# A change to a kernel

A Trainium2 kernel in raw Bass. Each change is traced through the code before it is run; then its result is given, and at the end why.

## The inputs

From the reference program:

~~~python
kernel_name = 'mk_cond_resid_d2_seqx_r8_2b165e'
~~~

The reference program's inputs, by name, type and shape:

~~~text
x: float32 [8, 256, 128]
cond_1024: float32 [8, 128]
L0_cond_weight: float32 [256, 256]
L0_cond_bias: float32 [256]
L1_cond_w_q: float32 [128, 128]
L1_cond_b_q: float32 [128]
L1_cond_w_k: float32 [128, 128]
L1_cond_b_k: float32 [128]
L1_cond_w_v: float32 [128, 128]
L1_cond_b_v: float32 [128]
L1_cond_w_o: float32 [128, 128]
L1_cond_b_o: float32 [128]
L1_cond_w_f1: float32 [128, 512]
L1_cond_b_f1: float32 [512]
L1_cond_w_f2: float32 [512, 128]
L1_cond_b_f2: float32 [128]
L1_cond_w_ada: float32 [128, 768]
L1_cond_b_ada: float32 [768]
~~~

## The kernel

This version passes the check below. Parts that the changes do not touch are left out, as marked.

~~~python
import math
from contextlib import ExitStack
import concourse.bass as bass
import numpy as np
from concourse import mybir
ALU = mybir.AluOpType
ACT = mybir.ActivationFunctionType
AX = mybir.AxisListType
F32 = mybir.dt.float32
F16 = mybir.dt.float16
I32 = mybir.dt.int32
P = 128
D = 128
# ... lines 14 to 19 stand in the diff
NH = 16
HD = D // NH
NI = 4
FF = 512
SW = 24
STACK = 32
VW = 32
VC = HD + 1
VP = 2 * VC
def _beta(a, b):
    return math.exp(math.lgamma(a) + math.lgamma(b) - math.lgamma(a + b))
MAXT = float(np.float32(1.0 - 1e-5))
M_CLIP = float(np.arctanh(np.float64(np.float32(1.0 - 1e-5))))
C_HEAD = _beta(HD / 2, 0.5) / _beta(D / 2, 0.5)
SCALE = 1.0 / math.sqrt(HD)
LN_EPS = 1e-6
EPS = 1e-7
ZS = 64.0
assert math.sqrt(NH) * M_CLIP / C_HEAD < M_CLIP
def batch_of(c, j, slot):
    return 2 * j + (slot ^ (c & 1))
def view(ap, *free):
# ... lines 42 to 51 stand in the diff
            uevac=63, usq=64, g=65, t2=68, clip2=67, gdot=68, gy=69, f1=71, gyevac=72, clip3=73, f2=76,
            f2sq=78, ffsq=80, fdot=79, norm3=83, fftanh=90, mob2=91, ffscale=96, out=97, add=98)
PSUM_USERS = ("ot0", "ot1", "oT", "wo", "uT", "g", "t2", "gy")
PSUM_TICKS = (TAIL["ot"][0], TAIL["ot"][1], TAIL["oT"], TAIL["wo"], TAIL["utrans"], TAIL["g"], TAIL["t2"],
              TAIL["gy"])
def tail_base(j):
    return LAST + 48 * (j + 1) + 4
END = tail_base(NJ - 1) + 120
USES = sorted((tail_base(j) + t, j, u) for j in range(NJ) for u, t in zip(PSUM_USERS, PSUM_TICKS))
TURN = {(j, u): n for n, (_, j, u) in enumerate(USES)}
def att_groups():
# ... lines 63 to 69 stand in the diff
    for b in range(NB):
        for i in range(NI):
            t = LAST + 24 * b + 6 * i
            out.append((2, b, i, (0, 1, 2, 3), 0, (3,), t))
            out.append((2, b, i, (0, 1), 1, (0, 1, 2, 3), t + 2))
            out.append((2, b, i, (2, 3), 1, (0, 1, 2, 3), t + 4))
    return out
def ugrnn_block_kernel(nc, x, cond, w0, b0, wq, bq, wk, bk, wv, bv, wo, bo, wf1, bf1, wf2, bf2, wada,
                       bada, out):
    ctx = ExitStack()
    with ctx:
        def sb(name, shape, dt=F32):
            return ctx.enter_context(nc.sbuf_tensor(name, shape, dt))
        def sem(name):
            return ctx.enter_context(nc.semaphore(name))
        ada_dram = nc.dram_tensor("ada_rows", [NB, 6 * D], F32, kind="Internal").ap()
        resid = sb("resid", [P, NT, D])
        state = sb("state", [P, (STEPS + 1) * SW + NB])
        xT = sb("xT", [P, STEPS * NB])
# ... lines 89 to 91 left out
        w0s = sb("w0s", [P, 2, D])
# ... lines 93 to 96 left out
        b0s = pr[0:1, 1, 0:2 * D].rearrange("p (a d) -> p a d", a=2)
        b0h = sb("b0h", [1, 2, 2, D], F16)
        onesh = sb("onesh", [1, 512], F16)
        ones = sb("ones", [1, P])
        identf = sb("identf", [P, P])
# ... lines 102 to 126 left out
        mv = sb("mv", [P, 2, NT, 2])
# ... lines 128 to 130 left out
        stat = sb("stat", [P, NS, NT])
# ... lines 132 to 144 left out
        V = sb("V", [P, NB, 2, NH, VP])
# ... lines 146 to 148 left out
            n = NC * D
            return flat[:, n * k:n * k + n].rearrange("p (c d) -> p c d", d=D)
        flat_y = yy.rearrange("p a n -> p (a n)")
        flat_w = tw.rearrange("p a j d -> p (a j d)")
        flat_e = early.rearrange("p a c d -> p (a c d)")
        def tail_buffer(n, flat, k):
            return [tiles_of(state, 2 * n), tiles_of(state, 2 * n + 1), tiles_of(flat, k),
                    tiles_of(flat, k + 1)]
        T_O = tail_buffer(0, xT, 0)
        T_OT = tail_buffer(1, xT, 2)
        T_M = tail_buffer(2, flat_y, 0)
        T_X = tail_buffer(3, flat_y, 2)
        T_F = tail_buffer(4, flat_w, 0)
        T_R = tail_buffer(5, flat_e, 0)
# ... lines 163 to 170 stand in the diff
                return 0, sbk[:, :]
            if part == 1:
                return 1 + g % 2, zb[:, 0, g % 2, :]
            return ((1, zb[:, 0, 0, :]), (2, zb[:, 0, 1, :]), (0, sbk[:, :]))[g % 3]
        def o_bank(part, b):
            return ob[:, :] if part < 2 else zb[:, 1, b % 2, :]
        def tail_bank(j, user):
            return (tb[:, 0, :], tb[:, 1, :], ob[:, :])[TURN[j, user] % 3]
        GROUPS = att_groups()
        load_scan, load_x0 = sem("load_scan"), sem("load_x0")
        load_x, load_rest = sem("load_x"), sem("load_rest")
# ... lines 182 to 188 stand in the diff
        gate_z, cand_z = sem("gate_z"), sem("cand_z")
        products = sem("products")
        step_in = sem("step_in")
        ada_ps, ada_sb, ada_dr, mod_in = sem("ada_ps"), sem("ada_sb"), sem("ada_dr"), sem("mod_in")
        w1T_ps, w1T_sb, gw_ps, gw_sb = sem("w1T_ps"), sem("w1T_sb"), sem("gw_ps"), sem("gw_sb")
        beta_ps, beta_sb = sem("beta_ps"), sem("beta_sb")
        bo_split = sem("bo_split")
        h_copied, h_transposed = sem("h_copied"), sem("h_transposed")
        dve_done, act_done, pool_done = sem("dve_done"), sem("act_done"), sem("pool_done")
        tok_moments, tok_norm, tok_a, tok_rho = sem("tok_moments"), sem("tok_norm"), sem("tok_a"), sem("tok_rho")
        tok_xn, tok_u, tok_u2, tok_usq, tok_clip = (sem("tok_xn"), sem("tok_u"), sem("tok_u2"),
                                                    sem("tok_usq"), sem("tok_clip"))
        tok_uT_ps, tok_uT = sem("tok_uT_ps"), sem("tok_uT")
        qkv_ps, qkv_copied, qkv_squared = sem("qkv_ps"), sem("qkv_copied"), sem("qkv_squared")
        qkv_reduced, factor_bits = sem("qkv_reduced"), sem("factor_bits")
        roots, factors = sem("roots"), sem("factors")
        qk_scaled, v_scaled, split_high, split_low = (sem("qk_scaled"), sem("v_scaled"),
                                                      sem("split_high"), sem("split_low"))
        stack_ps, q_stack, k_stack = sem("stack_ps"), sem("q_stack"), sem("k_stack")
        scores_ready, probs_ready, pv_done = sem("scores_ready"), sem("probs_ready"), sem("pv_done")
# ... lines 209 to 228 left out
        def tok_tiles(c):
            return slice(c, NT, NC)
# ... lines 231 to 234 left out
        def head_factors(eng, q, settled, fused):
# ... lines 236 to 238 left out
            for _ in range(3):
# ... lines 240 to 249 left out
        def q_cols(base, b, chunks):
            s = b % 2
            if len(chunks) == 1:
                c = chunks[0]
                return view(base[:, P * c + CH * (s ^ (c & 1)):P * c + CH * (s ^ (c & 1)) + 1],
                            [1, CH])
            first = base[:, CH * s:CH * s + 1]
            if len(chunks) == 2:
                return view(first, [CH * (3 - 2 * s), 2], [1, CH])
            return view(first, [2 * P, 2], [CH * (3 - 2 * s), 2], [1, CH])
        def at_ticks(now, start):
            while now[0] < start:
                yield
# ... lines 263 to 273 left out
        block = ctx.enter_context(nc.Block())
        def tile_dma(eng, dram, sbuf, c, slot, to_dram):
            par = c & 1
            d = bass.AP(dram.tensor, ((slot ^ par) * STEPS + CH * c) * D,
                        [[D, CH], [2 * STEPS * D, NJ], [1, D]])
            s = sbuf[CH * slot:CH * slot + CH, NJ * c:NJ * c + NJ, :]
# ... lines 280 to 283 left out
        def _(sp):
# ... lines 285 to 288 left out
            for c in range(1, NC):
                for slot in range(2):
                    tile_dma(sp, x, resid, c, slot, False).then_inc(load_x, 16)
# ... lines 292 to 308 left out
            for par in range(2):
                for slot in range(2):
                    sp.dma_start(mod[CH * slot:CH * slot + CH, par, :, :],
                                 bass.AP(ada_dram.tensor, (slot ^ par) * 6 * D,
                                         [[0, CH], [2 * 6 * D, NJ], [1, 6 * D]])).then_inc(mod_in, 16)
            for j in range(NJ):
                sp.wait_ge(res_ready, j + 1)
                for par in range(2):
                    for slot in range(2):
                        sp.dma_start(
                            bass.AP(out.tensor, (batch_of(par, j, slot) * STEPS + CH * par) * D,
                                    [[D, CH], [2 * CH * D, NC // 2], [1, D]]),
                            T_R[j][CH * slot:CH * slot + CH, par:NC:2, :])\
# ... lines 322 to 326 left out
        def _(pool):
            for slot in range(2):
                tile_dma(pool, x, resid, 0, slot, False).then_inc(load_x0, 16)
            done = [0]
            def settled(ins):
                done[0] += 1
                ins.then_inc(pool_done, 1)
                pool.wait_ge(pool_done, done[0])
            settled(pool.memset(identf[:, :], 0.0))
            pool.affine_select(out=identf[:, :], in_=identf[:, :], compare_op=ALU.not_equal, fill=1.0,
# ... lines 337 to 364 left out
            def ln_rho(k, sel, tag, wait):
                rho, off = st("rho" + tag, sel), st("off" + tag, sel)
                pool.wait_ge(*wait)
                settled(pool.tensor_tensor(rho, st("va" + tag, sel), neg_half[:, 0:rho.free_size()],
                                           ALU.pow))
                settled(times(off, mv[:, k, sel, 0], rho))
                return pool.tensor_scalar(off, off, -1.0, None, ALU.mult)
            def pool_xn(dst, src, tag, col):
                return pool.tensor_scalar(dst, src, st("rho" + tag, col), st("off" + tag, col),
                                          ALU.mult, ALU.add)
            def tokens(now):
                pool.wait_ge(mod_in, 64)
                for c in range(NC):
                    base, sel = tok_base(c), tok_tiles(c)
                    yield from at_ticks(now, base + TOK["norm"])
                    ln_norm(0, sel, "1", tok_norm, (tok_moments, c + 1))
                    yield from at_ticks(now, base + TOK["rho"])
                    ln_rho(0, sel, "1", (tok_a, c + 1)).then_inc(tok_rho, 1)
                    pool.wait_ge(tok_rho, c + 1)
                    yield from at_ticks(now, base + TOK["xn"])
                    if c:
                        pool.wait_ge(tok_uT_ps, c)
                    for j in range(2):
                        i = pool_xn(tu[:, j, :], resid[:, NJ * c + j, :], "1", tok_tile(c, j))
# ... lines 389 to 392 left out
                    yield from at_ticks(now, base + TOK["clip"])
                    pool.wait_ge(tok_usq, c + 1)
                    clip_factor(st("uclip1", sel), st("usq1", sel)).then_inc(tok_clip, 1)
                    for q in range(2):
                        yield from at_ticks(now, base + TOK["factor"][q])
# ... lines 398 to 400 left out
                        yield from at_ticks(now, base + TOK["values"][q])
                        pool.wait_ge(factors, 2 * c + q + 1)
                        for j in (2 * q, 2 * q + 1):
                            for slot in range(2):
                                pp = slice(CH * slot, CH * slot + CH)
# ... lines 406 to 411 left out
                            i.then_inc(v_scaled, 1)
                            pool.wait_ge(v_scaled, NJ * c + j + 1)
            def tail(j):
                def work(now):
                    sel, base, T = pair_tiles(j), tail_base(j), TAIL
                    def vector_norms(clip, sq, msq, n, rn):
                        settled(clip_factor(clip, sq))
                        settled(times(n, msq, clip))
                        settled(times(n, n, clip))
# ... lines 421 to 423 left out
                    yield from at_ticks(now, base + T["norm"])
# ... lines 425 to 433 left out
                    yield from at_ticks(now, base + T["xn"])
# ... lines 435 to 450 left out
                    pool.tensor_tensor(T_R[j], T_R[j], view(resid[:, j, 0:1], [NJ * D, NC], [1, D]),
                                       ALU.add).then_inc(res_ready, 1)
                return work
            tails = [tail(j) for j in range(NJ)]
            run(lambda t: None, [tokens, *tails])
        @block.tensor
        def _(pe):
            def transpose(dst, src, ident):
                k = src.ap[0][1]
                return pe.transpose(dst, src, ident[0:k, 0:k])
            def x_transposes(c):
                if c == 0:
                    pe.wait_ge(load_x0, 32)
                else:
# ... lines 465 to 480 stand in the diff
                                  start=False, stop=False, skip_group_check=True)
                        yield
            pe.wait_ge(load_scan, 64)
# ... lines 484 to 495 stand in the diff
            def step(t):
                pe.wait_ge(hi_ready, t + 1)
                for k in (1, 0):
                    for half in range(2):
                        z_part(prod_hi, half, k, t)
                pe.wait_ge(lo_ready, t + 1)
# ... lines 502 to 509 stand in the diff
                        pe.matmul(tb[0:NB, h, 128 * q:128 * q + 128], condT[:, :], wada_s[:, cols],
                                  start=(q == 0), stop=False, skip_group_check=True)
                        i = pe.matmul(tb[0:NB, h, 128 * q:128 * q + 128], ones[:, 0:NB],
                                      badar[:, cols], start=False, stop=True,
                                      skip_group_check=True)
# ... lines 515 to 529 stand in the diff
                                  start=(k == 0), stop=(k == 3))
                    yield
                for k in range(4):
                    i = pe.matmul(ob[0:1, 0:2 * D + 1], ffw[:, k, 2 * D:2 * D + 1], ffw[:, k, :],
# ... lines 534 to 540 stand in the diff
                for c in range(2, NC):
                    yield from at_ticks(now, CH * (c - 1) + 4)
                    yield from x_part(c)
            def tokens(now):
                pe.wait_ge(consts16, 1)
                for c in range(NC):
                    base = tok_base(c)
                    yield from at_ticks(now, base + TOK["transpose"])
                    if c == 0:
                        pe.wait_ge(ada_sb, 1)
                    else:
                        pe.wait_ge(q_stack, NT // NC * c)
                        pe.wait_ge(k_stack, NT // NC * c)
                    pe.wait_ge(h_copied, c + 1)
                    for j in range(NJ):
                        i = transpose(tb[:, 0, D * j:D * j + D], tus[:, j, :], identf)
                    i.then_inc(h_transposed, 1)
                    yield from at_ticks(now, base + TOK["utrans"])
                    pe.wait_ge(tok_u, c + 1)
                    pe.wait_ge(tok_u2, c + 1)
                    for j in range(NJ):
                        i = transpose(tb[:, 1, D * j:D * j + D], tu[:, j, :], identf)
                    i.then_inc(tok_uT_ps, 1)
                    for j in range(NJ):
                        for n in range(2):
                            yield from at_ticks(now, base + TOK["qkv"] + 2 * j + n)
# ... lines 567 to 570 left out
                            i = pe.matmul(tb[:, j % 2, 192 * n:192 * n + 192], tuT[:, j, :],
                                          wqkv[:, 192 * n:192 * n + 192], start=(n == 0), stop=(n == 1),
                                          skip_group_check=True)
                        i.then_inc(qkv_ps, 1)
                    for j in range(NJ):
                        yield from at_ticks(now, base + TOK["stack"][j])
# ... lines 577 to 582 left out
                        bank = tb[:, j % 2, :].bitcast(F16)
# ... lines 584 to 589 left out
            def attention(now):
                last = {}
                started = set()
                def values(gs):
                    pe.wait_ge(probs_ready, gs[-1] + 1)
                    part, b, i, _, kb, chunks, _ = GROUPS[gs[0]]
                    nq = CH * len(chunks)
                    if i == 0 and (b, part) not in started:
                        started.add((b, part))
                        if part < 2:
                            if NB * part + b:
                                pe.wait_ge(o_saved, NB * part + b)
                            else:
                                pe.wait_ge(beta_sb, 1)
                        elif b >= 2:
# ... lines 605 to 612 stand in the diff
                        c0 += 192
                    for g in gs:
                        for n, hg in enumerate(GROUPS[g][3]):
                            hd = NI * hg + i
                            window = view(V[:, b, kb, hd, 0:1], [1, VP])
                            if i % 2:
                                window = view(V[:, b, kb, hd - 1, VC:VC + 1], [1, VP])
                            ins = pe.matmul(bank[VW * hg:VW * hg + VP, c0:c0 + nq], window,
                                            pr[:, g % 4, nq * n:nq * n + nq],
                                            start=(i == 0 and kb == 0), stop=False,
                                            skip_group_check=True)
                    ins.then_inc(pv_done, len(gs))
                def scores(g):
                    part, b, i, hgs, kb, chunks, _ = GROUPS[g]
                    nq = CH * len(chunks)
                    c_need = {0: 1, 1: 2, 2: 3}[part]
# ... lines 629 to 633 left out
                    elif part == 0:
                        pe.wait_ge(beta_sb, 1)
                    last[k] = g
                    for n, hg in enumerate(hgs):
                        rows = slice(STACK * i, STACK * i + STACK)
                        q = q_cols(QT[rows, b // 2, hg, :], b, chunks)
                        ins = pe.matmul(bank[:, nq * n:nq * n + nq], KT[rows, hg, b, kb, :], q,
                                        start=(n == 0), stop=(n == len(hgs) - 1),
                                        skip_group_check=True)
                    ins.then_inc(scores_ready, 1)
                pe.wait_ge(pool_init, 1)
                waiting = []
                def oldest():
                    n = 2 if GROUPS[waiting[0]][4] == 1 else 1
                    return n
                for g in range(len(GROUPS)):
# ... lines 650 to 655 stand in the diff
                        del waiting[:n]
                yield from at_ticks(now, GROUPS[-1][6] + 2)
                while waiting:
                    n = oldest()
                    values(waiting[:n])
                    del waiting[:n]
            def tail(j):
                def work(now):
                    base, T = tail_base(j), TAIL
                    def bank(user):
                        n = TURN[j, user] - 3
                        if n >= 0:
                            _, i, before = USES[n]
                            pe.wait_ge(*{"ot0": (o_ready, NC * i + 2), "ot1": (o_ready, NC * i + 4),
# ... lines 670 to 673 left out
                    def products(user, left, right):
                        b = bank(user)
                        for c in range(NC):
                            ins = pe.matmul(b[:, D * c:D * c + D], left[:, c, :], right,
                                            start=(c == 0), stop=True, skip_group_check=True)
                        return ins
                    def transposes(user, src):
                        b = bank(user)
                        for c in range(NC):
                            ins = transpose(b[:, D * c:D * c + D], src[:, c, :], identf)
                        return ins
                    for q in range(2):
                        yield from at_ticks(now, base + T["ot"][q])
                        if q == 0:
                            pe.wait_ge(o_saved, 2 * NB + 2 * (j + 1))
                            if j == 0:
                                pe.wait_ge(k_stack, NT)
                        b = bank(f"ot{q}")
                        for c in (2 * q, 2 * q + 1):
                            for i in range(2):
                                c0 = 2 * P * (c % 2) + P * i
                                ins = transpose(b[:, c0:c0 + P], O[:, j, i, P * c:P * c + P], identf)
# ... lines 696 to 703 left out
                    for half in range(2):
                        pe.matmul(b, onesh[:, 0:P], boh[:, half].rearrange("p c d -> p (c d)"),
                                  start=(half == 0), stop=False, skip_group_check=True)
                    for c in range(NC):
                        ins = pe.matmul(b[:, D * c:D * c + D], T_OT[j][:, c, :], wo_s[:, :], start=False,
                                        stop=True, skip_group_check=True)
                    ins.then_inc(wo_ps, 1)
                    yield from at_ticks(now, base + T["utrans"])
# ... lines 712 to 718 left out
                    for c in range(NC):
                        ins = pe.matmul(b[:, c:c + 1], T_OT[j][:, c, :], gw[:, 2 * D:2 * D + 1],
                                        start=(c == 0), stop=True, skip_group_check=True)
# ... lines 722 to 725 left out
            tails = [tail(j) for j in range(NJ)]
            run(step, [prepare, tokens, attention, *tails])
        @block.scalar
        def _(act):
            done = [0]
            def settled(ins):
                done[0] += 1
                ins.then_inc(act_done, 1)
                act.wait_ge(act_done, done[0])
            act.wait_ge(condT_ps, 1)
            act.activation(state[:, 0:NB], tb[:, 0, 0:NB], ACT.Copy, scale=2.0).then_inc(condT_sb, 1)
            act.activation(condT[:, :], tb[:, 0, 0:NB], ACT.Copy).then_inc(condT_sb, 1)
            def copy_xT(c):
                act.wait_ge(xT_ps, c + 1)
# ... lines 740 to 758 stand in the diff
                act.activation(ada[:, D:2 * D], ada[:, D:2 * D], ACT.Copy, bias=1.0)
# ... lines 760 to 777 stand in the diff
                for c in range(NC):
                    base, sel = tok_base(c), tok_tiles(c)
                    tiles = range(NJ * c, NJ * c + NJ)
                    yield from at_ticks(now, base + TOK["hcopy"])
                    act.wait_ge(step_in, 2 * CH * (c + 1) + (1 if c < NC - 1 else 0))
                    first = state[:, SW * (CH * c + 1) + batch_of(c, 0, 0):][:, 0:1]
                    act.activation(tus[:, :, :].rearrange("p j (s t) -> p j s t", s=2),
                                   view(first, [2, NJ], [batch_of(c, 0, 1) - batch_of(c, 0, 0), 2],
                                        [SW, CH]), ACT.Copy).then_inc(h_copied, 1)
                    yield from at_ticks(now, base + TOK["xn"])
                    act.wait_ge(tok_rho, c + 1)
                    act.wait_ge(tok_moments, c + 1)
                    if c:
                        act.wait_ge(tok_uT_ps, c)
                    for j in (2, 3):
                        i = act.activation(tu[:, j, :], resid[:, NJ * c + j, :], ACT.Identity,
                                           scale=st("rho1", tok_tile(c, j)),
                                           bias=st("off1", tok_tile(c, j)))
                    i.then_inc(tok_xn, 1)
                    yield from at_ticks(now, base + TOK["uevac"])
                    act.wait_ge(tok_uT_ps, c + 1)
                    act.activation(tuT[:, :, :], tb[:, 1, :].rearrange("p (j t) -> p j t", j=NJ),
                                   ACT.Copy).then_inc(tok_uT, 1)
                    for q in range(2):
                        yield from at_ticks(now, base + TOK["usq"] + q)
# ... lines 803 to 806 left out
                    for j in range(NJ):
                        n = NJ * c + j
                        yield from at_ticks(now, base + TOK["qsq"] + 2 * j)
# ... lines 810 to 814 left out
                    def high(j):
# ... lines 816 to 825 left out
                    def queries(j):
                        act.wait_ge(stack_ps, NJ * c + j + 1)
                        act.activation(QT[:, j, :, P * c:P * c + P],
                                       tb[:, j % 2, :].bitcast(F16)[:, 0:512]
                                       .rearrange("p (g t) -> p g t", g=4), ACT.Copy)\
                            .then_inc(q_stack, 1)
                    for piece, j in ((high, 0), (high, 1), (queries, 0), (queries, 1), (high, 2), (high, 3),
                                     (queries, 2), (queries, 3)):
                        yield from at_ticks(now, base + TOK[piece.__name__][j])
                        piece(j)
            def attention(now):
                for g, (part, b, i, hgs, kb, chunks, tick) in enumerate(GROUPS):
                    yield from at_ticks(now, tick + 1)
                    n = CH * len(chunks) * len(hgs)
# ... lines 840 to 842 left out
                    act.activation(pr[:, g % 4, 0:n], score_bank(g)[1][:, 0:n], ACT.Exp, scale=SCALE)\
                        .then_inc(probs_ready, 1)
            def tail(j):
                def work(now):
# ... lines 847 to 852 left out
                    def scaled(dst, src, name, ready):
                        for c in range(NC):
                            act.activation(dst[:, c, :], src[:, c, :], ACT.Copy,
                                           scale=st(name, tok_tile(c, j))).then_inc(ready, 1)
# ... lines 857 to 868 left out
                    act.activation(st("ath", sel), st("an", sel), ACT.Tanh).then_inc(att_th, 1)
# ... lines 870 to 872 left out
                    yield from at_ticks(now, base + T["xn"])
                    act.wait_ge(v_rho, j + 1)
                    for c in (2, 3):
                        i = act.activation(T_O[j][:, c, :], T_X[j][:, c, :], ACT.Identity,
                                           scale=st("rho2", tok_tile(c, j)),
                                           bias=st("off2", tok_tile(c, j)))
                    i.then_inc(v_xn2, 1)
                    yield from at_ticks(now, base + T["uevac"])
                    act.wait_ge(v_uT_ps, j + 1)
                    act.activation(T_OT[j], of_bank("uT"), ACT.Copy).then_inc(v_uT, 1)
                    yield from at_ticks(now, base + T["usq"])
# ... lines 884 to 893 left out
                    act.activation(st("fth", sel), st("fn", sel), ACT.Tanh).then_inc(ff_th, 1)
# ... lines 895 to 901 left out
        def _(dve):
# ... lines 903 to 905 left out
                ins.then_inc(dve_done, 1)
            def settle():
                dve.wait_ge(dve_done, done[0])
            def settled(ins):
                done_(ins)
                settle()
            dve.memset(ones[:, :], 1.0)
            dve.memset(onesh[:, :], 1.0)
            dve.wait_ge(load_scan, 64)
            for k, off in ((0, D), (1, 0)):
                s = ZS * (1.0, 0.5)[k]
                dve.tensor_scalar(w0s[:, k, :], w0x[:, off:off + D], s, None, ALU.mult)
                dve.tensor_scalar(whs[:, 0, k, :], w0h[:, off:off + D], s / 4, None, ALU.mult)
                dve.tensor_scalar(whs[:, 1, k, :], w0h[:, off:off + D], s / 2, None, ALU.mult)
# ... lines 920 to 928 stand in the diff
            settled(dve.tensor_scalar(prod[:, 0:NB], state[:, 0:NB], 2.0, None, ALU.mult))
            done_(dve.tensor_copy(prod_hi[:, :], prod[:, :]))
            settle()
            dve.tensor_tensor(prod_lo[:, :], prod[:, :], prod_hi[:, :], ALU.subtract)\
                .then_inc(lo_ready, 1)
            dve.wait_ge(w_split, 1)
            dve.memset(tmp[:, 0, 0, 0:1], 0.0).then_inc(hi_ready, 1)
            def step(t):
                r = state[:, SW * t:SW * t + 32]
                dve.wait_ge(step_in, 2 * t + 1)
                if t < STEPS - 1:
                    dve.scalar_tensor_tensor(prod_hi[:, :], r[:, 16:32], 1.0, r[:, 0:16], ALU.add,
                                             ALU.mult).then_inc(hi_ready, 1)
                dve.scalar_tensor_tensor(prod[:, :], r[:, 16:32], 1.0, r[:, 0:16], ALU.add,
                                         ALU.mult).then_inc(products, 1)
                dve.wait_ge(products, t + 1)
                if t < STEPS - 1:
                    dve.tensor_tensor(prod_lo[:, :], prod[:, :], prod_hi[:, :], ALU.subtract)\
                        .then_inc(lo_ready, 1)
# ... lines 948 to 955 stand in the diff
                yield
            def artanh(k, sel, tag, wait, ready, per_piece):
                c = st("cl" + tag, sel)
                size = c.free_size()
                om, op, w, ef, lo, hi_, z, d, zz, l = (tmp[:, k, i, 0:size] for i in range(10))
                eb, mb = itmp[:, k, 0, 0:size], itmp[:, k, 1, 0:size]
                r2, half = math.sqrt(2.0), 0.5 * math.log(2.0)
                n = 0
                dve.wait_ge(*wait)
                chain = (
                    (lambda: dve.tensor_scalar(om, c, -1.0, 1.0, ALU.mult, ALU.add), 0),
                    (lambda: dve.tensor_scalar(op, c, r2, r2, ALU.mult, ALU.add), 1),
                    (lambda: dve.reciprocal(om, om), 1),
                    (lambda: dve.tensor_tensor(w, op, om, ALU.mult), 1),
# ... lines 970 to 976 left out
                    (lambda: dve.tensor_scalar(ef, eb, -127.0, half, ALU.add, ALU.mult), 1),
                    (lambda: dve.tensor_tensor(z, lo, hi_, ALU.mult), 1),
                    (lambda: dve.tensor_tensor(d, c, z, ALU.subtract), 1),
# ... lines 980 to 1000 left out
            def tokens(now):
                for c in range(NC):
                    base, sel = tok_base(c), tok_tiles(c)
                    yield from at_ticks(now, base + TOK["resid"])
                    dve.wait_ge(h_transposed, c + 1)
                    dve.wait_ge(xT_ps, NC)
                    for q in range(2):
                        r = resid[:, NJ * c + 2 * q:NJ * c + 2 * q + 2, :]
                        done_(dve.scalar_tensor_tensor(
                            r, tb[:, 0, 256 * q:256 * q + 256].rearrange("p (j t) -> p j t", j=2), 0.5,
                            r, ALU.mult, ALU.add))
                        yield
                    yield from at_ticks(now, base + TOK["moments"])
                    settle()
                    for j in range(NJ):
                        done_(dve.bn_stats(bnst[:, j, :], resid[:, NJ * c + j, :]))
# ... lines 1017 to 1022 left out
                    yield from at_ticks(now, base + TOK["artanh"])
                    yield from artanh(0, sel, "1", (tok_norm, c + 1), tok_a, 3 if c < NC - 1 else 99)
                    yield from at_ticks(now, base + TOK["modulate"])
# ... lines 1026 to 1033 left out
                    for j in range(NJ):
                        n = NJ * c + j
                        yield from at_ticks(now, base + TOK["yevac"] + 2 * j)
                        dve.wait_ge(qkv_ps, n + 1)
                        if j == 0:
                            dve.wait_ge(tok_clip, c + 1)
                            if c:
                                dve.wait_ge(v_scaled, NJ * c)
                        dve.scalar_tensor_tensor(y[:, j, :], tb[:, j % 2, 0:3 * D],
                                                 st("uclip1", tok_tile(c, j)), bqkvb[:, :], ALU.mult,
                                                 ALU.add).then_inc(qkv_copied, 1)
                        if j:
                            yield from at_ticks(now, base + TOK["qreduce"] + 2 * (j - 1))
                            head_sums(c, j - 1)
                    yield from at_ticks(now, base + TOK["qreduce"] + 2 * (NJ - 1))
                    head_sums(c, NJ - 1)
                    def scale(j, _):
# ... lines 1051 to 1064 left out
                    def low(j, k):
                        n = NJ * c + j
                        dve.wait_ge(split_high, n + 1)
                        src = view(y[:, j, D * k:D * k + 1], [HD, NH], [0, 2], [1, HD])
                        q0 = view(qs[:, n % 2, k, 0, 0, 0:1], [4 * HD, NH], [(2, 1)[k] * HD, 2], [1, HD])
                        q1 = view(qs[:, n % 2, k, 0, (1, 2)[k], 0:1], [4 * HD, NH],
                                  [(2, 1)[k] * HD, 2], [1, HD])
                        ins = dve.tensor_tensor(q1, src, q0, ALU.subtract)
                        if k:
                            ins.then_inc(split_low, 1)
                    def keys(j, _):
                        dve.wait_ge(q_stack, NJ * c + j + 1)
                        other = 2 * P * (batch_of(c, j, 1) - batch_of(c, j, 0)) + CH
                        dst = view(KT[:, 0, batch_of(c, j, 0), c // 2, 0:1], [NB * 2 * P, 4],
                                   [other, 2], [1, CH])
# ... lines 1080 to 1087 stand in the diff
                            yield
                            piece(j, 1)
            def head_sums(c, j):
                n, q = NJ * c + j, j // 2
                dve.wait_ge(qkv_squared, n + 1)
                dve.tensor_reduce(hsum[:, q, 48 * (j % 2):48 * (j % 2) + 48],
                                  ysq[:, n % 2, :].rearrange("p (h d) -> p h d", d=HD), AX.X,
                                  ALU.add).then_inc(qkv_reduced, 1)
                if j % 2 == 0:
                    return
                dve.wait_ge(qkv_reduced, n + 1)
                done_(dve.tensor_reduce(hsum[:, q, NH2:NA2],
                                        hsum[:, q, 0:NH2].rearrange("p (a h) -> p a h", h=NH), AX.X,
                                        ALU.add))
                settle()
# ... lines 1103 to 1108 left out
            def attention(now):
                for g, (part, b, i, hgs, *_rest) in enumerate(GROUPS):
                    if i < NI - 1 or part == 2 and hgs != (2, 3):
                        continue
                    nxt = g + 1 if part < 2 else min(g + 3, len(GROUPS) - 1)
                    tick = GROUPS[nxt][6] if g + 1 < len(GROUPS) else GROUPS[g][6] + 2
# ... lines 1115 to 1117 left out
                    bank = o_bank(part, b)
                    if part < 2:
                        chunks = (0, 1) if part == 0 else (2,)
                        n = CH * len(chunks)
                        first = q_cols(O[:, j, 0, :], b, chunks)
                        dst = view(first, [NC * P, 2], *[list(d) for d in list(first.ap)[1:]])
                        src = view(bank[:, 0:1], [P, 2], [CH, len(chunks)], [1, CH])
                        if part == 1:
                            src = view(bank[:, 0:1], [P, 2], [1, CH])
                        dve.tensor_copy(dst, src).then_inc(o_saved, 1)
                    else:
                        if b == 0:
                            dve.wait_ge(o_saved, 2 * NB)
                        dst = view(O[:, j, 0, CH * s:CH * s + 1], [2 * P, 4], [CH * (3 - 2 * s), 2],
                                   [1, CH])
                        dve.tensor_tensor(dst, bank.rearrange("p (a c q) -> p a c q", a=4, c=2),
                                          dst, ALU.add).then_inc(o_saved, 1)
            def mobius(j, sel, pre, dots, x2s, clip):
# ... lines 1136 to 1140 left out
                done_(dve.tensor_tensor(tau, tau, clip, ALU.mult))
# ... lines 1142 to 1154 left out
                done_(dve.tensor_tensor(st(pre + "P", sel), al, den, ALU.mult))
                return dve.tensor_tensor(st(pre + "Q", sel), w, den, ALU.mult)
            def tail(j):
                def work(now):
# ... lines 1159 to 1171 left out
                    x1 = view(resid[:, j, 0:1], [NJ * D, NC], [1, D])
# ... lines 1173 to 1211 left out
                    yield from at_ticks(now, base + T["artanh"])
                    yield from artanh(1 + j, sel, "2", (v_norm, j + 1), v_a, 2 if j < NJ - 1 else 99)
                    yield from at_ticks(now, base + T["modulate"])
# ... lines 1215 to 1271 left out
def kernel(**inputs):
# ... lines 1273 to 1276 left out
    for name in _INS:
        a = np.ascontiguousarray(inputs[name])
        arrays[f"in_{name}_dram"] = a
        args.append(nc.dram_tensor(f"in_{name}_dram", a.shape, mybir.dt.from_np(a.dtype),
                                   kind="ExternalInput").ap())
    args.append(nc.dram_tensor("out_0_dram", (NB, STEPS, D), F32, kind="ExternalOutput").ap())
# ... lines 1283 to 1285 left out
~~~

## The check

Each version is built for the chip and then run in the instruction-level simulator with its race detector on. The run must end, and the outputs must be finite and agree with the reference within bounds. A version can fail by a data race, a semaphore race, a deadlock, NaN or inf, wrong values, a read of memory that it has not written, or a refusal by the build. The simulator fills memory that was never written with NaN and refuses most reads of bytes that still belong to an earlier tile.

## Change 1, to the kernel above

~~~diff
--- before.py
+++ after.py
@@ -14,6 +14,7 @@
 NB = 8
 STEPS = 256
 CH = 64
+FIRST = 16
 NC = STEPS // CH
 NJ = NB // 2
 NT = NC * NJ
@@ -42,10 +43,10 @@
     return bass.AP(ap.tensor, ap.offset, [list(ap.ap[0])] + [list(f) for f in free])
 def tok_base(c):
     return CH * (c + 1)
-TOK = dict(hcopy=0, transpose=1, resid=2, moments=4, norm=7, artanh=10, rho=16, xn=18, modulate=20,
-           utrans=22, uevac=23, usq=24, clip=25, qkv=26, yevac=28, qsq=29, qreduce=31, factor=(34, 41),
-           scale=(42, 43, 50, 51), high=(43, 44, 51, 52), low=(44, 46, 52, 54), stack=(46, 48, 54, 56),
-           queries=(47, 49, 55, 57), keys=(48, 52, 56, 58), values=(43, 52))
+TOK = dict(hcopy=0, transpose=1, resid=2, moments=4, norm=7, artanh=9, rho=16, xn=18, modulate=21,
+           utrans=23, uevac=24, usq=25, clip=26, qkv=26, yevac=28, qsq=29, qreduce=31, factor=(34, 39),
+           scale=(40, 41, 46, 47), high=(41, 42, 47, 48), low=(42, 44, 50, 52), stack=(44, 46, 52, 54),
+           queries=(45, 47, 53, 55), keys=(48, 49, 54, 56), values=(46, 51))
 LAST = STEPS + 54
 TAIL = dict(ot=(0, 2), o=(1, 3), oT=5, oevac=7, wo=8, m=14, wosq=15, asq=18, adot=15, norm=20, tanh=27,
             mob=28, ascale=33, x2=34, norm2=38, artanh=42, rho2=52, xn=55, modulate=58, utrans=61,
@@ -63,7 +64,8 @@
     out = []
     for b in range(NB):
         for i in range(NI):
-            out.append((0, b, i, (0, 1, 2, 3), 0, (0, 1), tok_base(1) + 60 + 2 * (NI * b + i)))
+            t = tok_base(1) + 51 + 2 * (NI * b + i)
+            out.append((0, b, i, (0, 1, 2, 3), 0, (0, 1), t if t < tok_base(2) + 26 else t + 8))
     for b in range(NB):
         for i in range(NI):
             out.append((1, b, i, (0, 1, 2, 3), 0, (2,), tok_base(2) + 60 + NI * b + i))
@@ -163,8 +165,14 @@
         scr_a = sb("scr_a", [P, 4, D])
         zb = ctx.enter_context(nc.psum_tensor("zb", [P, 2, 2, 512], F32))
         tb = ctx.enter_context(nc.psum_tensor("tb", [P, 2, 512], F32))
-        sbk = ctx.enter_context(nc.psum_tensor("sbk", [P, 512], F32))
-        ob = ctx.enter_context(nc.psum_tensor("ob", [P, 512], F32))
+        firsts = ctx.enter_context(nc.psum_tensor("firsts", [P, 2, 512], F32))
+        sbk, ob = firsts[:, 0, :], firsts[:, 1, :]
+        def z_bank(t, k):
+            if t < FIRST:
+                return (sbk, ob)[k]
+            return zb[:, t // CH % 2, k, :]
+        def xT_bank(c):
+            return tb[:, 1, :] if c == 0 else sbk[:, :]
         def score_bank(g):
             part = GROUPS[g][0]
             if part == 0:
@@ -182,7 +190,7 @@
         consts = sem("consts")
         consts16 = sem("consts16")
         pool_init = sem("pool_init")
-        w_split = sem("w_split")
+        x_split, w_split = sem("x_split"), sem("w_split")
         condT_ps, condT_sb = sem("condT_ps"), sem("condT_sb")
         xT_ps, xT_sb = sem("xT_ps"), sem("xT_sb")
         hi_ready, lo_ready = sem("hi_ready"), sem("lo_ready")
@@ -465,16 +473,25 @@
                     pe.wait_ge(load_x, 32 * (NC - 1))
                     pe.wait_ge(xT_sb, c)
                 for j in range(NJ):
-                    i = transpose(sbk[:, D * j:D * j + D], resid[:, NJ * c + j, :], identf)
+                    i = transpose(xT_bank(c)[:, D * j:D * j + D], resid[:, NJ * c + j, :], identf)
                 i.then_inc(xT_ps, 1)
+            def first_x_part():
+                n = NB * FIRST
+                for k in range(2):
+                    pe.matmul(z_bank(0, k)[:, 0:n], w0s[:, k, :], xT[:, 0:n], start=True, stop=False,
+                              skip_group_check=True)
+                    for half in range(2):
+                        pe.matmul(z_bank(0, k)[:, 0:n], b0h[:, half, k, :], onesh[:, 0:n],
+                                  start=False, stop=False, skip_group_check=True)
             def x_part(c):
                 for k in range(2):
-                    for q in range(4):
-                        if q == 0 and k == 0:
+                    for q in range(1 if c == 0 else 0, 4):
+                        if k == 0 and c and q == 0:
                             pe.wait_ge(xT_sb, c + 1)
                         pe.matmul(zb[:, c % 2, k, 128 * q:128 * q + 128], w0s[:, k, :],
                                   xT[:, 512 * c + 128 * q:512 * c + 128 * q + 128],
-                                  start=(q == 0), stop=False, skip_group_check=True)
+                                  start=(q == (1 if c == 0 else 0)), stop=False,
+                                  skip_group_check=True)
                         yield
                     for half in range(2):
                         pe.matmul(zb[:, c % 2, k, :], b0h[:, half, k, :], onesh[:, :],
@@ -484,12 +501,12 @@
             pe.wait_ge(consts, 1)
             transpose(tb[:, 0, 0:NB], condr[:, :], identf).then_inc(condT_ps, 1)
             x_transposes(0)
-            pe.wait_ge(w_split, 1)
-            for _ in x_part(0):
-                pass
+            pe.wait_ge(x_split, 1)
+            pe.wait_ge(xT_sb, 1)
+            first_x_part()
             def z_part(src, half, k, t):
                 for p in range(2):
-                    i = pe.matmul(zb[:, t // CH % 2, k, NB * (t % CH):NB * (t % CH) + NB],
+                    i = pe.matmul(z_bank(t, k)[:, NB * (t % CH):NB * (t % CH) + NB],
                                   whh[:, half, p, k, :], src[:, NB * p:NB * p + NB],
                                   start=False, stop=False, skip_group_check=True)
                 return i
@@ -502,8 +519,10 @@
                 z_part(prod_lo, 0, 1, t).then_inc(gate_z, 1)
                 z_part(prod_lo, 0, 0, t).then_inc(cand_z, 1)
             def prepare(now):
+                yield from at_ticks(now, 1)
+                yield from x_part(0)
+                yield from at_ticks(now, 12)
                 pe.wait_ge(load_rest, LOADS_REST)
-                yield from at_ticks(now, 2)
                 for h in range(2):
                     for q in range(3):
                         cols = slice(384 * h + 128 * q, 384 * h + 128 * q + 128)
@@ -515,15 +534,15 @@
                         yield
                 i.then_inc(ada_ps, 1)
                 for c in range(1, NC):
-                    yield from at_ticks(now, 9 + 4 * c)
+                    yield from at_ticks(now, 16 + 3 * c)
                     x_transposes(c)
-                yield from at_ticks(now, 23)
+                yield from at_ticks(now, 27)
                 yield from x_part(1)
                 for k in range(4):
                     i = transpose(ob[:, D * k:D * k + D], w1[:, D * k:D * k + D], identf)
                     yield
                 i.then_inc(w1T_ps, 1)
-                yield from at_ticks(now, 43)
+                yield from at_ticks(now, 45)
                 pe.wait_ge(w1T_sb, 1)
                 for k in range(4):
                     i = pe.matmul(sbk[:, 0:2 * D + 1], ffw[:, k, 0:D], ffw[:, k, :],
@@ -534,7 +553,7 @@
                                   start=(k == 0), stop=(k == 3))
                     yield
                 i.then_inc(gw_ps, 1)
-                yield from at_ticks(now, 56)
+                yield from at_ticks(now, 59)
                 pe.wait_ge(gw_sb, 1)
                 pe.matmul(sbk[:, 0:D + 1], ones[:, :], gwrow[:, :], start=True, stop=True)\
                     .then_inc(beta_ps, 1)
@@ -605,8 +624,8 @@
                             pe.wait_ge(o_saved, 2 * NB + b - 1)
                         else:
                             pe.wait_ge(step_in, 2 * STEPS)
-                        if part == 1 and b == 0 or part == 0 and b == 0 or part == 2 and b == 0:
-                            pe.wait_ge(v_scaled, NT if part == 2 else 2 * NJ)
+                        if part != 1:
+                            pe.wait_ge(v_scaled, NJ * (3 if part == 2 else 1) + b // 2 + 1)
                     bank = o_bank(part, b)
                     c0 = 256 * (i // 2) if part == 2 else 128 * (i // 2)
                     if part == 2 and kb == 0:
@@ -650,6 +669,8 @@
                     yield from at_ticks(now, GROUPS[g][6])
                     scores(g)
                     waiting.append(g)
+                    if GROUPS[g][0] == 0:
+                        yield
                     while len(waiting) >= oldest() + (1 if GROUPS[g][0] == 0 else 2):
                         n = oldest()
                         values(waiting[:n])
@@ -740,19 +761,20 @@
                 first = xT[:, STEPS // NC * NB * c + batch_of(c, 0, 0):][:, 0:1]
                 s = batch_of(c, 0, 1) - batch_of(c, 0, 0)
                 act.activation(view(first, [2, NJ], [s, 2], [NB, CH]),
-                               sbk[:, :].rearrange("p (j s t) -> p j s t", j=NJ, s=2),
+                               xT_bank(c).rearrange("p (j s t) -> p j s t", j=NJ, s=2),
                                ACT.Copy).then_inc(xT_sb, 1)
             copy_xT(0)
             def step(t):
                 r = state[:, SW * t:SW * t + 32]
-                p, k = t // CH % 2, NB * (t % CH)
+                k = NB * (t % CH)
                 act.wait_ge(gate_z, t + 1)
-                act.activation(r[:, 24:32], zb[:, p, 1, k:k + NB], ACT.Tanh, scale=-1.0 / ZS)
+                act.activation(r[:, 24:32], z_bank(t, 1)[:, k:k + NB], ACT.Tanh, scale=-1.0 / ZS)
                 act.wait_ge(cand_z, t + 1)
-                act.activation(r[:, 8:24].rearrange("p (a b) -> p a b", a=2), zb[:, p, :, k:k + NB],
-                               ACT.Tanh, scale=1.0 / ZS).then_inc(step_in, 1)
+                z = firsts[:, :, k:k + NB] if t < FIRST else zb[:, t // CH % 2, :, k:k + NB]
+                act.activation(r[:, 8:24].rearrange("p (a b) -> p a b", a=2), z, ACT.Tanh,
+                               scale=1.0 / ZS).then_inc(step_in, 1)
             def prepare(now):
-                yield from at_ticks(now, 12)
+                yield from at_ticks(now, 18)
                 act.wait_ge(ada_ps, 1)
                 act.activation(ada[:, 0:384], tb[0:NB, 0, 0:384], ACT.Copy)
                 settled(act.activation(ada[:, 384:768], tb[0:NB, 1, 0:384], ACT.Copy))
@@ -760,18 +782,18 @@
                 act.activation(ada[:, 4 * D:5 * D], ada[:, 4 * D:5 * D], ACT.Copy, bias=1.0)\
                     .then_inc(ada_sb, 1)
                 for c in range(1, NC):
-                    yield from at_ticks(now, 10 + 4 * c)
+                    yield from at_ticks(now, 17 + 3 * c)
                     copy_xT(c)
-                yield from at_ticks(now, 40)
+                yield from at_ticks(now, 43)
                 act.wait_ge(w1T_ps, 1)
                 act.activation(ffw[:, :, 0:D], ob[:, :].rearrange("p (k n) -> p k n", k=4), ACT.Copy)\
                     .then_inc(w1T_sb, 1)
-                yield from at_ticks(now, 54)
+                yield from at_ticks(now, 58)
                 act.wait_ge(gw_ps, 1)
                 act.activation(gw[:, 0:2 * D], sbk[:, 0:2 * D], ACT.Copy)
                 act.activation(gw[:, 2 * D:2 * D + 1], sbk[:, 2 * D:2 * D + 1], ACT.Copy, scale=2.0)
                 act.activation(gwrow[:, :], ob[0:1, D:2 * D + 1], ACT.Copy).then_inc(gw_sb, 1)
-                yield from at_ticks(now, 58)
+                yield from at_ticks(now, 61)
                 act.wait_ge(beta_ps, 1)
                 act.activation(b12[:, :], sbk[:, 0:D + 1], ACT.Copy).then_inc(beta_sb, 1)
             def tokens(now):
@@ -920,9 +942,9 @@
                 done_(dve.tensor_scalar(b0s[:, k, :], b0row[:, off:off + D], s, (0.0, s)[k],
                                         ALU.mult, ALU.add))
             settle()
-            dve.tensor_copy(b0h[:, 0], b0s[:, :, :])
+            settled(dve.tensor_copy(b0h[:, 0], b0s[:, :, :]))
+            dve.tensor_tensor(b0h[:, 1], b0s[:, :, :], b0h[:, 0], ALU.subtract).then_inc(x_split, 1)
             settled(dve.tensor_copy(whh[:, 0], whs[:, :, :, :]))
-            dve.tensor_tensor(b0h[:, 1], b0s[:, :, :], b0h[:, 0], ALU.subtract)
             dve.tensor_tensor(whh[:, 1], whs[:, :, :, :], whh[:, 0], ALU.subtract).then_inc(w_split, 1)
             done_(dve.memset(prod[:, NB:2 * NB], 0.0))
             dve.wait_ge(condT_sb, 2)
@@ -948,8 +970,8 @@
                 dve.scalar_tensor_tensor(state[:, SW * (t + 1):SW * (t + 1) + NB], prod[:, 0:NB], 0.5,
                                          prod[:, NB:2 * NB], ALU.mult, ALU.add).then_inc(step_in, 1)
             def prepare(now):
+                yield from at_ticks(now, 12)
                 dve.wait_ge(load_rest, LOADS_REST)
-                yield from at_ticks(now, 3)
                 rows = view(bor[:, 0:1], [0, NC], [1, D])
                 settled(dve.tensor_copy(boh[:, 0], rows))
                 dve.tensor_tensor(boh[:, 1], rows, boh[:, 0], ALU.subtract).then_inc(bo_split, 1)
@@ -1080,8 +1102,8 @@
                         dve.tensor_copy(dst, tb[:, j % 2, :].bitcast(F16)[:, 512:1024]
                                         .rearrange("p (g s t) -> p g s t", g=4, s=2))\
                             .then_inc(k_stack, 1)
-                    for piece, j in ((scale, 0), (scale, 1), (low, 0), (low, 1), (keys, 0), (scale, 2),
-                                     (scale, 3), (keys, 1), (low, 2), (low, 3), (keys, 2), (keys, 3)):
+                    for piece, j in ((scale, 0), (scale, 1), (low, 0), (low, 1), (scale, 2), (scale, 3),
+                                     (keys, 0), (keys, 1), (low, 2), (low, 3), (keys, 2), (keys, 3)):
                         yield from at_ticks(now, base + TOK[piece.__name__][j])
                         piece(j, 0)
                         if piece is low:
~~~

### Trace

1. The hunks, in order.
- `FIRST = 16` is new.
- TOK: `artanh` goes 10→9. `modulate` through `clip` move one tick later. `factor`, `scale`, `high`, `low`, `stack`, `queries`, `keys` and `values` are retimed.
- Part 0 groups start at `tok_base(1) + 51`, two ticks apart, with 8 ticks added from tick 218 on.
- `sbk` and `ob` become halves of `firsts`. `z_bank` and `xT_bank` are new.
- Semaphore `x_split` is new.
- `x_transposes(0)` goes to `tb` bank 1. `first_x_part` is new. `x_part(0)` skips q=0.
- The PE prologue waits on `x_split` and `xT_sb` instead of `w_split`. `z_part` uses `z_bank`.
- PE, ACT and DVE prepare ticks change.
- The V wait becomes per batch. Part 0 gets a `yield` after `scores`.
- ACT `copy_xT` and `step` follow the new banks. DVE splits b0h first. The DVE piece list puts scale 2, 3 before keys 0.

2. PSUM space. `zb` has 4 banks, `tb` 2 and `firsts` 2 (2×512 fp32), so 8 banks as before. `sbk` and `ob` are now [P, 512] access patterns. Their uses (`sbk[:, 0:D + 1]`, `ob[0:1, ...]`, `.rearrange`) are slices of a pattern, as `r[:, 24:32]` already is.

3. Prologue operands. `first_x_part` reads w0s, b0h, onesh and xT[:, 0:128]. w0s and onesh are written by DVE before the `settle()` ahead of b0h. b0h[:, 0] is settled before the subtract reads it. That subtract carries `x_split`, last in the strict FIFO of VectorE. xT chunk 0 comes from `copy_xT(0)`, covered by `pe.wait_ge(xT_sb, 1)`. Columns NB*t for t<16 are 0..127, which matches n=128.

4. Removed `w_split` wait on PE: who orders whh before `z_part`? DVE executes `dve.wait_ge(w_split, 1)` and only then the memset that increments `hi_ready` to 1. PE waits `hi_ready >= 1` in step 0. whh[:, 0] is settled before whh[:, 1] subtracts it. The order is transitive and holds.

5. Written bits. In `sbk` and `ob`, the start=True matmul clears the bank and sets columns 0..127. The two bias matmuls and z_part then add there. In zb pair 0, q=1 starts, q=2 and q=3 find clear bits and overwrite, then bias covers columns 0..511. Columns 0..127 get bias only and no step reads them. At t=16 z_part writes column 128, whose bits are set. The Trainium skill's PSUM page gives this rule: without first_mm, add where the bit is set and overwrite where it is clear.

6. Is `x_part(0)` finished before step 16? It starts at tick 1 and yields 3+2 times for each k, 10 in all, so it ends near tick 11. The next stage waits for tick 12. ACT reads zb only from t=16, after `gate_z`, which follows in PE order. MATMULs complete in program order.

7. Reuse of `sbk` and `ob`. `x_transposes(1)` writes sbk at tick 19, after PE passed `hi_ready` for t=16. DVE raised that after ACT's step 15 `step_in`, so the last read of sbk and ob is over. `x_transposes(2)` at 22 waits `xT_sb >= 2` (ACT tick 20), and `x_transposes(3)` at 25 waits for 3 (ACT 23). w1T writes ob at about 39–42.

8. `tb` bank 1. Chunk 0's transposes are read by `copy_xT(0)`, and PE has `xT_sb >= 1` before anything else. ada overwrites tb at 12–17. The condT reads of bank 0 precede copy_xT in ACT's FIFO. During the prologue ACT may read bank 0 while PE writes bank 1, which are different banks.

9. Prepare chain. ada_ps is on a tick-17 matmul and ACT waits at 18. x_part(1) runs 27–38, w1T 39–42, ACT 43, PE 45–52, ACT 58, PE 59, ACT 61. Each consumer is at or after its producer, and tokens start at 64.

10. How much backward wait is tolerable? PE step n+1 needs `hi_ready` and `lo_ready` n+2, made by DVE step n, ahead of the DVE workers of tick n. A worker at tick n can therefore wait for a PE worker at n+1, unless that PE tick itself needs something later from the blocked engine.

11. Stack pipeline for one chunk. scale 0 is at 40, high 0 at 41, low 0 at 42–43, stack 0 at 44, queries 0 at 45, keys 0 at 48. For j=1: low 44–45, stack 46, queries 47, keys 49. For j=2: scale 46, high 47 (slot freed by stack 0 at 44), low 50–51, stack 52, queries 53, keys 54. For j=3: high 48, low 52–53, stack 54, queries 55, keys 56. Stack 2 reuses tb bank 0 after queries 0 at 45 and keys 0 at 48. No order reverses. Some waits stand in lines left out, but every producer has an earlier tick.

12. Pool: `values[0]` = 46 is above `factor[1]` = 39, as 43 was above 41 before. If both stand in one loop, factor 1 is issued after values 0. Pool has an empty step, and values 0 needs only `factors` 2c+1, so this is an issue order without a cycle. DVE's scale(2) merely waits.

13. Part 0 V wait. v_scaled rises once per (c, j), so `NJ * 1 + b // 2 + 1` is 5 for b=0 and 8 for b=7: exactly tile (1, b//2). Chunk 0 came earlier. Part 2 needs 13..16, tile (3, b//2). Part 1 reads kb 0 only, after part 0's b=7 waited for 8. The reads are covered.

14. Part 0 scores start at 179. Tile (1,0) keys are at 176, tile 1 at 177, tile 2 at 182 and tile 3 at 184. b=4 is scored at 211. The q_stack/k_stack waits in `scores` are left out. `c_need = {0: 1, ...}` is a chunk index, which fits a per-tile count, but a wait for 8 at tick 179 would deadlock before stack 2 at 180. The printed lines do not show such a wait.

15. The new `yield`: values(g) now goes out at tick(g+1)+1, and DVE's save is placed at `GROUPS[g+1][6]` + 1, the same tick. Does it lock? Save ticks are 188, 196, 204, 212, 228, 236, 244. The PE ticks needed are 188, 196, 204, 212, 228, 236, 244. For c=2, 236 is relative 44 (stack 0), needing DVE's low half at 43 (tick 235). 244 is stack 2, needing low at 51 (tick 243). Both are DVE token work one tick before the save, and tokens stand before attention in PE's run list. DVE's list is not printed. Part 1 already had the same one-tick lag.

16. Score order. Exp of g is at tick+1 and the next score at tick+2, in one bank. The last part 0 tick is 179+62+8 = 249, with its yield at 250, ahead of part 1 at 252. QT, KT and V writes for later tiles or chunks touch other bytes than the reads.

17. Weighing: no printed line yields a race, unwritten read or wrong column. The riskiest new access is step 16 switching from `firsts` to zb while sbk is reused at tick 19. It is closed by `pe.wait_ge(hi_ready, t + 1)` behind ACT's `step_in`. The remaining doubt is a deadlock from the unseen stack waits or from the DVE list order. A pass is forecast.

Verdict before the run: it passes the check (chance of passing: 80 in 100).

### Result

The version passed the check.

## Why change 1 passed

A near version failed with a data race:

~~~text
RaceCondition: Single-core race (core 0)
READ(V) without proper synchronization with prior op WRITE(V) which is Pool instruction #200, but this READ is only synchronized with Pool instructions through #198.
Prior Instruction I-500 :  PL TensorTensor wait:S[pool_done]>=147 out=[dt.float32@V_set+295200:[[4608, 64], [18, 16], [1, 8]]] in=[dt.float32@yy_set+147712:[[2304, 64], [1, 128]], dt.float32@hfac_set+12320:[[192, 64], [1, 16], [0, 8]]] op=AluOpType.mult  update:S[v_scaled]++1
[cut]
~~~

From that version to this one:

~~~diff
--- before.py
+++ after.py
@@ -626,5 +626,5 @@
                             pe.wait_ge(step_in, 2 * STEPS)
                         if part != 1:
-                            pass
+                            pe.wait_ge(v_scaled, NJ * (3 if part == 2 else 1) + b // 2 + 1)
                     bank = o_bank(part, b)
                     c0 = 256 * (i // 2) if part == 2 else 128 * (i // 2)
~~~

The place that the near version breaks is PE's read of V. Before the change PE waited at b == 0, for `2 * NJ` = 8 in parts 0 and 1 and `NT` = 16 in part 2. Now each batch waits only for its own tile, with `NJ * (3 if part == 2 else 1) + b // 2 + 1`. Pool raises `v_scaled` once per (c, j) tile, so part 0 waits for 5 to 8 and part 2 for 13 to 16. Part 1 reads kb 0 only, behind part 0's b = 7 wait for 8 on the same queue.

The near version has `pass` there and raced on V. The message names the write. Offset 295200 is 64·4608 + 288: partitions from 64, b = 0, kb = 1. Under `batch_of`, that half holds batch 0 for odd c, so this is tile (3, 0), whose increment is the 13th. Part 2 with b = 0 waits for exactly 13. The read is not printed; it is likely part 2's first kb = 1 product for b = 0, ordered only through Pool #198 while the write is #200.

The deciding rule comes from code and message: a PE read of V must be ordered after the Pool instruction that wrote it; here, for tile (3, 0), the wait on the `v_scaled` increment which that instruction carries does this. The skill's page on the architecture agrees that engines synchronize only through semaphores.

On a chip. No chip run of this version is shown, and a pass in the simulator leaves that open.

The trace in hindsight. The forecast was right. Step 13 decided it: its counts, 5 for b = 0, 8 for b = 7 and 13..16 for part 2, recount correctly, and the near run confirms, for tile (3, 0), that this wait is needed. Step 12 hedges with "If both stand in one loop"; the printed Pool loop over `q` holds both. Steps 11, 14 and 15 rest partly on left-out lines: the stack waits, the waits in `scores` and DVE's worker list. The pass settles, for the simulator, the deadlock doubt from those lines. Step 17 ranks the switch from `firsts` to zb as riskiest; no run tests that place by breaking it.

To carry over. When one wait for all tiles is split into per-batch waits, recount the producer's increments up to the last tile each batch reads, for every phase, and check that a phase without its own wait follows a sufficient one on the same queue.
